# A change to a kernel

A Trainium2 kernel in raw Bass. Each change is traced through the code before it is run; then its result is given, and at the end why.

## The inputs

The reference program's inputs, by name, type and shape:

~~~text
dense_ctx: float32 [512, 16]
ids: int32 [512, 32]
tbl_0: float32 [125000, 32]
tbl_1: float32 [125000, 32]
tbl_2: float32 [1250, 32]
tbl_3: float32 [125000, 32]
tbl_4: float32 [1250, 32]
tbl_5: float32 [1250, 32]
tbl_6: float32 [1000, 32]
tbl_7: float32 [1250, 32]
tbl_8: float32 [1000, 32]
tbl_9: float32 [12500, 32]
tbl_10: float32 [1250, 32]
tbl_11: float32 [125000, 32]
tbl_12: float32 [1000, 32]
tbl_13: float32 [125000, 32]
tbl_14: float32 [125000, 32]
tbl_15: float32 [125000, 32]
tbl_16: float32 [1000, 32]
tbl_17: float32 [1000, 32]
tbl_18: float32 [12500, 32]
tbl_19: float32 [1000, 32]
tbl_20: float32 [1250, 32]
tbl_21: float32 [1000, 32]
tbl_22: float32 [1000, 32]
tbl_23: float32 [1000, 32]
tbl_24: float32 [1000, 32]
tbl_25: float32 [1000, 32]
tbl_26: float32 [1250, 32]
tbl_27: float32 [12500, 32]
tbl_28: float32 [1250, 32]
tbl_29: float32 [1000, 32]
tbl_30: float32 [1000, 32]
tbl_31: float32 [1250, 32]
W_top1: float32 [272, 512]
b_top1: float32 [512]
W_top2: float32 [512, 256]
b_top2: float32 [256]
W_top3: float32 [256, 1]
L0_rec_W0: float32 [1024, 128]
L0_rec_W1: float32 [4096, 128]
~~~

## The kernel

This version passes the check below. Parts that the changes do not touch are left out, as marked.

~~~python
from contextlib import ExitStack
import concourse.bass as bass
from concourse import mybir
FP32 = mybir.dt.float32
INT32 = mybir.dt.int32
ALU = mybir.AluOpType
ACT = mybir.ActivationFunctionType
P = 128
B, F, D = 512, 32, 32
J = 128
CTX = 16
N1, N2 = 512, 256
T = B // P
Q = P // D
G = P // Q
HALF = F // 2
F4 = F // 4
BANK = 512
NEAR_PAIRS = 2 * F4 * (F4 - 1)
NEAR = NEAR_PAIRS + HALF
SQ = F4 * F4
FAR = 2 * SQ
PAIRS = NEAR + FAR
CROSS = HALF * HALF
LW = SQ + CROSS + HALF + SQ
WIDE = F + HALF
SIDE = P // 2
TWO = Q // 2
QUAD = BANK // P
QPC = 2
GC = QPC * QUAD
X = GC * Q
CT = P // X
NC = T * CT
SLOTS = 2
KEPT = 2 * CT
HPB = BANK // J
NF, NN = HALF // HPB, F // HPB
SQUARED = F4
M1, M2 = N1 // P, N2 // P
def build(nc, dense_ctx, ids, table, starts, w_top1, b_top1, w_top2, b_top2, w_top3, w0, w1, out):
    with ExitStack() as ctx:
        def sbuf(name, shape, dt=FP32):
            return ctx.enter_context(nc.sbuf_tensor(name, shape, dt))
        def sem(name):
            return ctx.enter_context(nc.semaphore(name))
# ... lines 47 to 49 left out
        one = sbuf("one", [1, 1])
        rows = sbuf("rows", [P, CT, GC * D])
        stems = sbuf("stems", [P, SLOTS, GC, SIDE])
        blocks = sbuf("blocks", [P, SLOTS, GC, TWO, F])
        pairs = sbuf("pairs", [P, SLOTS, GC, PAIRS])
        w1_sb = sbuf("w1_sb", [P, F, J])
        w0_sb = sbuf("w0_sb", [P, F4, J])
        w_near = sbuf("w_near", [P, NEAR])
        w_rest = sbuf("w_rest", [P, LW])
        v_near = sbuf("v_near", [P, F, J])
        v_far = sbuf("v_far", [P, HALF, J])
        v_square = sbuf("v_square", [P, SQUARED, J])
        moved_near = sbuf("moved_near", [P, F, NEAR])
        moved_far = sbuf("moved_far", [P, HALF, P])
        moved_square = sbuf("moved_square", [P, SQUARED, F // SQUARED, F])
        ident = sbuf("ident", [P, P])
        fold = sbuf("fold", [P, X])
        w0_space = sbuf("w0_space", [P, 2 * F * F])
        w0_rows = w0_space[:, 0:F * F].rearrange("p (k j) -> p k j", j=J)
        w0_flat = w0_space[:, F * F:2 * F * F]
        w0_t = w0_flat.rearrange("p (a c) -> p a c", a=F)
        left_space = sbuf("left_space", [P, F * LW])
        left = left_space[:, 0:F * LW]
        near_first = sbuf("near_first", [P, CT * F * X])
        w1_flat = w1_sb[:, :, :].rearrange("p h j -> p (h j)")
        def chunks(flat, start, rows):
            return [flat[:, start + n * rows * X:start + (n + 1) * rows * X].rearrange("p (h x) -> p h x", x=X)
                    for n in range(CT)]
        near_t = chunks(near_first, 0, F) + chunks(left_space, 0, F)
        far_t = chunks(w0_space, 0, HALF) + chunks(left_space, F * P, HALF)
        at = (F + HALF) * P
        field_t = chunks(w1_flat, 0, F4) + chunks(left_space, at, F4)
        square_t = chunks(w1_flat, F4 * P, SQUARED) + chunks(left_space, at + F4 * P, SQUARED)
        at += (F4 + SQUARED) * P
        inter = left_space[:, at:at + 2 * P].rearrange("p (k x) -> p k x", k=2)
        at += 2 * P
        hid1 = left_space[:, at:at + M1 * P].rearrange("p (m x) -> p m x", m=M1)
        at += M1 * P
        hid2 = left_space[:, at:at + M2 * P].rearrange("p (m x) -> p m x", m=M2)
        at += M2 * P
        parts = left_space[:, at:at + 2 * J].rearrange("p (k j) -> p k j", k=2)
        top1 = sbuf("top1", [P, 2, N1])
        top1_ctx = sbuf("top1_ctx", [CTX + 1, N1])
# ... lines 93 to 98 left out
        psum = ctx.enter_context(nc.psum_tensor("psum", [P, 8, BANK], FP32))
        WIDE_COL = BANK // 2
        near_bank = [psum[:, n, :].rearrange("p (x h) -> p h x", h=F) for n in range(2)]
        far_bank = psum[:, 2:4, 0:WIDE_COL].rearrange("p r (x h) -> p h r x", h=HALF)
        wide_bank = psum[:, 2:4, WIDE_COL:BANK].rearrange("p r (x k f) -> p k f r x", k=F // F4, f=F4)
        def side_of(sums, side):
            return sums.rearrange("p f (r s x) -> p s f r x", r=2, s=QPC)[:, side]
        ps_parts = psum[:, 4, 0:2 * J].rearrange("p (k j) -> p k j", k=2)
        ps_x = psum[:, 5, 0:2 * P].rearrange("p (k x) -> p k x", k=2)
# ... lines 108 to 114 left out
        turned = [psum[:, 7, n * GC * F:(n + 1) * GC * F] for n in range(SLOTS)]
        def view(flat, start, *dims):
            return bass.AP(flat.tensor, flat.offset + start, [flat.ap[0], *dims])
        def left_at(h, a, c):
            a, c = min(a, c), max(a, c)
            if a < HALF <= c:
                return h * LW + SQ + a * HALF + c - HALF
            if c < HALF:
                return h * LW + a * F4 + c - F4
            return h * LW + SQ + CROSS + HALF + (a - HALF) * F4 + c - HALF - F4
        def others(quarter):
            half = quarter // 2
            return ((4 * half + 1 - quarter) * F4, F4), ((1 - half) * HALF, HALF)
        def near_row(s, quarter, i):
            return 4 * sum(F4 - r for r in range(1, s)) + quarter * (F4 - s) + i
# ... lines 130 to 168 left out
        far_formed = sem("far_formed")
        near_formed = sem("near_formed")
        near_saved = sem("near_saved")
        far_saved = sem("far_saved")
        fields_saved = sem("fields_saved")
        squares_saved = sem("squares_saved")
        parts_summed = sem("parts_summed")
        parts_saved = sem("parts_saved")
        x_summed = sem("x_summed")
        x_saved = sem("x_saved")
        h1_summed = sem("h1_summed")
        h1_ready = sem("h1_ready")
        h2_summed = sem("h2_summed")
        h2_ready = sem("h2_ready")
        y_summed = sem("y_summed")
        y_saved = sem("y_saved")
        y_stored = sem("y_stored")
        block = ctx.enter_context(nc.Block())
        w0_v = w0.rearrange("(r f c) j -> r c f j", r=Q, f=F4)
        FAR_AT, SQUARE_AT, NEAR_AT = NN, NN + NF, NN + NF + SQUARED // HPB
        STARTS = [start_row[:, :, f] for f in range(F)]
        def v_bank(n):
            return 4 + n % 3
        @block.sync
        def _(sp):
            sp.dma_start(ids_sb[:, :], ids).then_inc(ids_loaded, 16)
            for n in range(2):
                part = slice(n * QUAD, (n + 1) * QUAD)
                sp.dma_start(w0_rows[:, part, :], w0.rearrange("(k p) j -> p k j", p=P)[:, part, :]
                             ).then_inc(w0_loaded[n], 16)
            sp.dma_start(dense[:, :, :], dense_ctx.rearrange("(t p) c -> p t c", p=P)).then_inc(dense_loaded, 16)
            w1_v = w1.rearrange("(h m) j -> m h j", m=J)
            for n in range(4):
                part = slice(n * F4, (n + 1) * F4)
                sp.dma_start(w1_sb[:, part, :], w1_v[:, part, :]).then_inc(w1_loaded[n], 16)
            for r in range(Q):
                sp.dma_start(w0_sb[r * F:(r + 1) * F, :, :], w0_v[r]).then_inc(w0_packed, 16)
            with nc.allow_non_contiguous_dma(reason="a few hundred biases"):
                for dst, src in (
                    (top1[:, :, :], w_top1[0:2 * J, :].rearrange("(k p) n -> p k n", p=P)),
                    (top1_ctx[0:CTX, :], w_top1[2 * J:2 * J + CTX, :]),
                    (top1_ctx[CTX:CTX + 1, :], b_top1.unsqueeze(0)),
                    (top2[:, :, :], w_top2.rearrange("(k p) n -> p k n", p=P)),
                    (top3[:, :], w_top3.rearrange("(k p) n -> p (k n)", p=P)),
                    (bias2[:, :], b_top2.rearrange("(k p) -> p k", p=P)),
                ):
                    sp.dma_start(dst, src).then_inc(tower_loaded, 16)
            sp.wait_ge(y_saved, T)
            sp.dma_start(out.rearrange("b o -> o b"), y_row[:, :]).then_inc(y_stored, 16)
            sp.wait_ge(y_stored, 16)
        @block.gpsimd
        def _(pool):
            for f in range(F // 2, F):
                last = nc.gpsimd.memset(STARTS[f], float(starts[f]))
            last.then_inc(starts_set, 1)
            nc.gpsimd.memset(ident[:, :], 0.0).then_inc(ident_cleared, 1)
            pool.wait_ge(ident_cleared, 1)
            nc.gpsimd.affine_select(out=ident[:, :], in_=ident[:, :], compare_op=ALU.not_equal, fill=1.0,
                                    base=0, pattern=[[-1, P]], channel_multiplier=1).then_inc(ident_ready, 1)
            pool.wait_ge(idx_ready, 1)
            for c in range(NC):
                if c >= CT:
                    pool.wait_ge(rows_turned, c - CT + 1)
                for j in range(GC):
                    g = c * GC + j
                    pool.indirect_dma_start(rows[:, c % CT, j * D:(j + 1) * D], None, table,
                                            bass.IndirectOffsetOnAxis(idx[:, g:g + 1], 0)
                                            ).then_inc(gathered[c % CT], 16)
        @block.vector
        def _(dve):
# ... lines 239 to 241 left out
            last.then_inc(starts_set, 1)
            nc.vector.memset(blocks[:, :, :, :, :], 0.0).then_inc(blocks_cleared, 1)
            nc.vector.memset(dense_t[:, :, :], 1.0).then_inc(ones_set, 1)
            dve.wait_ge(starts_turned, 1)
            dve.wait_ge(ids_loaded, 16)
            nc.vector.tensor_scalar(idx[:, :], ids_sb[:, :], ps_start, None, ALU.add).then_inc(idx_ready, 1)
            nc.vector.memset(stems[:, :, :, WIDE:SIDE], 0.0).then_inc(stems_cleared, 1)
            dve.wait_ge(w0_turned, 2)
            nc.vector.tensor_copy(w0_flat[:, BANK:2 * BANK], psum[:, 5, :]).then_inc(w0_t_saved, 1)
            dve.wait_ge(w0_t_saved, 2)
            swapped = w0_t.rearrange("p a c -> p c a")
            for at, first, second in ((0, (0, F4), (F4, HALF)), (SQ, (0, HALF), (HALF, F)),
# ... lines 254 to 256 left out
                nc.vector.tensor_tensor(w_rest[:, at:at + n].rearrange("p (a c) -> p a c", a=a.stop - a.start),
                                        w0_t[:, a, c], swapped[:, a, c], ALU.add)
            nc.vector.tensor_copy(w_rest[:, SQ + CROSS:SQ + CROSS + HALF],
                                  w0_flat[:, HALF * (F + 1):F * F:F + 1]).then_inc(w_rest_ready, 1)
            nc.vector.tensor_copy(w_near[:, NEAR_PAIRS:NEAR], w0_flat[:, 0:HALF * F:F + 1])
            for s in range(1, F4):
                n, start = F4 - s, near_row(s, 0, 0)
                steps = (F4 * (F + 1), 4), (F + 1, n)
                last = nc.vector.tensor_tensor(w_near[:, start:start + 4 * n].rearrange("p (u i) -> p u i", u=4),
                                               view(w0_flat, s, *steps), view(w0_flat, s * F, *steps), ALU.add)
            last.then_inc(w_near_ready, 1)
            near_flat = moved_near[:, :, :].rearrange("p h r -> p (h r)")
            for s in range(1, F4):
                nc.vector.memset(view(near_flat, near_row(s, 0, 0), (F4 * NEAR + F4 - s, 4), (NEAR, F4),
                                      (1, F4 - s)), 0.0)
            last = nc.vector.memset(view(near_flat, NEAR_PAIRS, (F4 * NEAR + F4, 2), (NEAR, F4), (1, F4)), 0.0)
            last.then_inc(near_cleared, 1)
            nc.vector.memset(moved_square[:, :, :, HALF:F], 0.0).then_inc(square_cleared, 1)
            dve.wait_ge(ident_ready, 1)
            nc.vector.tensor_reduce(fold[:, :], ident[:, :].rearrange("p (u x) -> p x u", x=X),
                                    mybir.AxisListType.X, ALU.add).then_inc(fold_ready, 1)
            def left_view(h, a, c, steps):
                here = left_at(h, a, c)
                return view(left, here, *((left_at(h + x, a + y, c + z) - here, n) for (x, y, z), n in steps))
            def form_moved_far(half):
                i, j, c = half * HALF, half * HALF + F4, (1 - half) * HALF
                for n in range(2):
                    dst = moved_far[:, n * F4:(n + 1) * F4, half * SQ:(half + 1) * SQ].rearrange(
                        "p h (i j) -> p h i j", i=F4)
                    last = nc.vector.tensor_tensor(
                        dst,
                        left_view(i, j, c + n * F4, (((0, 0, 1), F4), ((1, 0, 0), F4), ((0, 1, 0), F4))),
                        left_view(j, i, c + n * F4, (((0, 0, 1), F4), ((0, 1, 0), F4), ((1, 0, 0), F4))), ALU.add)
                last.then_inc(moved_far_ready, 1)
            def add_own_far(half):
                dve.wait_ge(moved_far_ready, half + 1)
                i, h = half * HALF, (1 - half) * HALF
                for n in range(2):
                    cols = moved_far[:, n * F4:(n + 1) * F4, half * SQ:(half + 1) * SQ]
                    last = nc.vector.tensor_tensor(
                        cols, cols, left_view(h + n * F4, i, i + F4, (((1, 0, 0), F4), ((0, 0, 1), SQ))), ALU.add)
                last.then_inc(own_far_added, 1)
            def form_moved_near(quarter):
                for s in range(1, F4):
                    n, row = F4 - s, near_row(s, quarter, 0)
                    i, j = quarter * F4, quarter * F4 + s
                    for c, nc_ in others(quarter):
                        last = nc.vector.tensor_tensor(
                            moved_near[:, c:c + nc_, row:row + n],
                            left_view(i, j, c, (((0, 0, 1), nc_), ((1, 1, 0), n) if n > 1 else ((0, 0, 0), 1))),
                            left_view(j, i, c, (((0, 0, 1), nc_), ((1, 1, 0), n) if n > 1 else ((0, 0, 0), 1))),
                            ALU.add)
                return last
            def form_moved_near_squares():
                for quarter in range(2):
                    row, i = NEAR_PAIRS + quarter * F4, quarter * F4
                    for c, n in others(quarter):
                        last = nc.vector.tensor_copy(moved_near[:, c:c + n, row:row + F4],
                                                     left_view(i, i, c, (((0, 0, 1), n), ((1, 1, 0), F4))))
                return last
            def add_own_squares():
                dve.wait_ge(squares_copied, 1)
                for quarter in (2, 3):
                    for h, n in others(quarter):
                        cols = moved_square[:, :, h // SQUARED:(h + n) // SQUARED,
                                            (quarter - 2) * F4:(quarter - 1) * F4].rearrange("p f r i -> p r f i")
                        i = quarter * F4
                        last = nc.vector.tensor_tensor(
                            cols, cols, left_view(i, i, h, (((0, 0, SQUARED), n // SQUARED), ((0, 0, 1), SQUARED),
                                                            ((1, 1, 0), F4))), ALU.add)
                last.then_inc(moved_square_ready, 1)
            def add_moved(k):
                dve.wait_ge(v_saved, k + 1)
                dve.wait_ge(v_turned, k + 1)
                v = v_near[:, k * HPB:(k + 1) * HPB, :].rearrange("p h j -> p (h j)")
                nc.vector.tensor_tensor(v, v, psum[:, v_bank(NEAR_AT + k), :], ALU.add).then_inc(v_added, 1)
            def turn_rows(c):
                dve.wait_ge(gathered[c % CT], (c // CT + 1) * GC * 16)
                if c >= SLOTS:
                    dve.wait_ge(products_ready, c - SLOTS + 1)
                    dve.wait_ge(blocks_ready, c - SLOTS + 1)
                    dve.wait_ge(near_formed, c - SLOTS + 1)
                nc.vector.transpose(stems[:, c % SLOTS, :, 0:F], rows[:, c % CT, :]).then_inc(stems_ready, 1)
                nc.vector.transpose(turned[c % SLOTS], rows[:, c % CT, :]).then_inc(rows_turned, 1)
            def form_products(c):
                dve.wait_ge(rows_turned, c + 1)
                dve.wait_ge(stems_ready, c + 1)
                own = pairs[:, c % SLOTS, :, :]
                by_quarter = turned[c % SLOTS].rearrange("p (g u f) -> p g u f", g=GC, u=4)
                fields = stems[:, c % SLOTS, :, 0:F].rearrange("p g (u f) -> p g u f", u=4)
                for s in range(1, F4):
                    n, start = F4 - s, near_row(s, 0, 0)
                    nc.vector.tensor_tensor(own[:, :, start:start + 4 * n].rearrange("p g (u i) -> p g u i", u=4),
                                            by_quarter[:, :, :, 0:n], fields[:, :, :, s:F4], ALU.mult)
                shape = [P, GC, F4, F4]
                for half in range(2):
                    start = NEAR + half * SQ
                    last = nc.vector.tensor_tensor(
                        own[:, :, start:start + SQ].rearrange("p g (i j) -> p g i j", i=F4),
                        by_quarter[:, :, 2 * half, :].unsqueeze(3).to_broadcast(shape),
                        fields[:, :, 2 * half + 1, :].unsqueeze(2).to_broadcast(shape), ALU.mult)
                last.then_inc(products_ready, 1)
            def save_far(c):
                if c >= KEPT:
                    dve.wait_ge(parts_summed, c - KEPT + 1)
                dve.wait_ge(far_formed, c + 1)
                for side in range(QPC):
                    fields = side_of(field_t[c % KEPT], side)
                    for k in range(F // F4):
                        last = nc.vector.tensor_copy(fields[k * F:(k + 1) * F],
                                                     wide_bank[side * SIDE:side * SIDE + F, k])
                last.then_inc(fields_saved, 1)
                dve.wait_ge(squares_saved, c + 1)
                nc.vector.tensor_copy(far_t[c % KEPT].rearrange("p h (r x) -> p h r x", r=2), far_bank
                                      ).then_inc(far_saved, 1)
            turn_rows(0)
            form_products(0)
            dve.wait_ge(near_cleared, 1)
            dve.wait_ge(left_saved, F // 4)
            form_moved_far(0)
            for quarter in range(2):
                form_moved_near(quarter)
            form_moved_near_squares().then_inc(moved_near_ready, 1)
            turn_rows(1)
            form_products(1)
            dve.wait_ge(left_saved, F // 2 * 3 // 4)
            form_moved_near(2)
            dve.wait_ge(left_saved, F // 2)
            form_moved_far(1)
            add_own_far(0)
            add_own_far(1)
            form_moved_near(3).then_inc(moved_near_ready, 1)
            add_own_squares()
            save_far(0)
            turn_rows(2)
            form_products(2)
            save_far(1)
            for k in range(NN):
                add_moved(k)
            for c in range(3, NC):
                save_far(c - 1)
                turn_rows(c)
                form_products(c)
            save_far(NC - 1)
        @block.scalar
        def _(act):
            def form_blocks(c):
                act.wait_ge(stems_ready, c + 1)
                if c >= SLOTS:
                    act.wait_ge(near_formed, c - SLOTS + 1)
                slot = c % SLOTS
                fields = stems[:, slot, :, 0:F]
                nc.scalar.activation(stems[:, slot, :, F:WIDE], fields[:, :, HALF:F], ACT.Square)
                yield
                nc.scalar.activation(pairs[:, slot, :, NEAR_PAIRS:NEAR], fields[:, :, 0:HALF], ACT.Square)
                if c == 0:
                    act.wait_ge(blocks_cleared, 1)
                    act.wait_ge(stems_cleared, 1)
                for q in range(Q):
                    yield
                    own = slice(q * D, (q + 1) * D)
                    last = nc.scalar.copy(blocks[own, slot, :, q % TWO, :], fields[own, :, :])
                last.then_inc(blocks_ready, 1)
                yield
            def save_v(n, dst):
                act.wait_ge(v_formed, n + 1)
                nc.scalar.copy(dst.rearrange("p h j -> p (h j)"), psum[:, v_bank(n), :]).then_inc(v_saved, 1)
            def save_near(c):
                if c >= KEPT:
                    act.wait_ge(parts_summed, c - KEPT + 1)
                act.wait_ge(far_formed, c + 1)
                for side in range(QPC):
                    squares = side_of(square_t[c % KEPT], side)
                    for k in range(F // F4):
                        last = nc.scalar.copy(squares[k * F:(k + 1) * F],
                                              wide_bank[side * SIDE + F:(side + 1) * SIDE, k])
                last.then_inc(squares_saved, 1)
                act.wait_ge(near_formed, c + 1)
                for r in range(2):
                    nc.scalar.copy(near_t[c % KEPT][:, :, r * X // 2:(r + 1) * X // 2], near_bank[r]
                                   ).then_inc(near_saved, 1)
            def save_parts(c):
                act.wait_ge(parts_summed, c + 1)
                if c:
                    act.wait_ge(x_summed, c)
                nc.scalar.copy(parts, ps_parts).then_inc(parts_saved, 1)
            def save_x(t):
                act.wait_ge(x_summed, (t + 1) * CT)
                nc.scalar.copy(inter, ps_x).then_inc(x_saved, 1)
            def tower_step(k, t):
                if k == 0:
                    act.wait_ge(h1_summed, t + 1)
                    nc.scalar.activation(hid1, ps_h1, ACT.Relu).then_inc(h1_ready, 1)
                if k == 1:
                    act.wait_ge(h2_summed, t + 1)
                    for m in range(M2):
                        last = nc.scalar.activation(hid2[:, m, :], ps_h2[:, m, :], ACT.Relu,
                                                    bias=bias2[:, m:m + 1])
                    last.then_inc(h2_ready, 1)
                if k == 2:
                    act.wait_ge(y_summed, t + 1)
                    nc.scalar.copy(y_row[:, t * P:(t + 1) * P], ps_y).then_inc(y_saved, 1)
            act.wait_ge(w0_turned, 1)
            nc.scalar.copy(w0_flat[:, 0:BANK], psum[:, 4, :]).then_inc(w0_t_saved, 1)
            act.wait_ge(dense_turned, 1)
            act.wait_ge(ones_set, 1)
            nc.scalar.copy(dense_t[0:CTX, :, :].rearrange("p t x -> p (t x)"), psum[0:CTX, 6, :]
                           ).then_inc(dense_saved, 1)
            pieces = form_blocks(0)
            for k in range(F // 2):
                act.wait_ge(left_formed, k + 1)
                b = 2 * (k % 2)
                nc.scalar.copy(left[:, 2 * k * LW:2 * (k + 1) * LW].rearrange("p (h w) -> p h w", h=2),
# ... lines 470 to 472 left out
            for _ in pieces:
                pass
            act.wait_ge(left_saved, F // 2)
            act.wait_ge(square_cleared, 1)
            nc.scalar.copy(moved_square[:, :, :, 0:HALF].rearrange("p f r i -> p r f i"),
                           view(left, SQ + CROSS, (SQUARED * LW, F // SQUARED), (LW, SQUARED), (1, HALF))
                           ).then_inc(squares_copied, 1)
            pieces = form_blocks(1)
            for k in range(NN):
                save_v(k, v_near[:, k * HPB:(k + 1) * HPB, :])
                next(pieces, None)
            for _ in pieces:
                pass
            save_near(0)
            for k in range(NF):
                save_v(FAR_AT + k, v_far[:, k * HPB:(k + 1) * HPB, :])
            for _ in form_blocks(2):
                pass
            save_near(1)
            for k in range(SQUARED // HPB):
                save_v(SQUARE_AT + k, v_square[:, k * HPB:(k + 1) * HPB, :])
            act.wait_ge(tower_loaded, 16 * 6)
            for c in range(CT - 1, NC):
                k = c - 3 if c < KEPT else c - 2
                t, step = divmod(c - KEPT + 1, CT)
                save_near(c - 1)
                if c in (KEPT - 1, NC - 1):
                    if c == KEPT - 1:
                        save_x(t)
                    save_parts(k)
                    tower_step(0, t)
                    if c == NC - 1:
                        tower_step(1, t)
                    k += 1
                for _ in form_blocks(c):
                    pass
                if c > KEPT and k % CT == 0:
                    save_x(k // CT - 1)
                save_parts(k)
                if KEPT - 1 < c < NC - 1 and step < 3:
                    tower_step(step, t)
            save_near(NC - 1)
            tower_step(2, T - 2)
            save_parts(NC - 1)
            save_x(T - 1)
            for half in range(2):
                act.wait_ge(h1_summed, T + half)
                m = half * M1 // 2
                nc.scalar.activation(hid1[:, m:m + M1 // 2, :],
                                     psum[:, (6, 0)[half], 0:M1 // 2 * P].rearrange("p (m x) -> p m x", x=P),
                                     ACT.Relu).then_inc(h1_ready, 1)
            for m in range(M2):
                act.wait_ge(h2_summed, T + m)
                nc.scalar.activation(hid2[:, m, :], last_h2[m], ACT.Relu, bias=bias2[:, m:m + 1]
                                     ).then_inc(h2_ready, 1)
            act.wait_ge(y_summed, T)
            nc.scalar.copy(y_row[:, (T - 1) * P:T * P], last_y).then_inc(y_saved, 1)
        @block.tensor
        def _(pe):
            def mm(*args, **kw):
                return nc.tensor.matmul(*args, **kw)
            def form_chunk(c):
                pe.wait_ge(blocks_ready, c + 1)
                pe.wait_ge(products_ready, c + 1)
                slot = c % SLOTS
                halves = [slice(n * SIDE, (n + 1) * SIDE) for n in range(2)]
                if c:
                    pe.wait_ge(fields_saved, c)
                    pe.wait_ge(squares_saved, c)
                    pe.wait_ge(far_saved, c)
                for n in range(QUAD):
                    for side, columns in enumerate(halves):
                        for r, own in enumerate(halves):
                            g = side * QUAD + n
                            mm(psum[columns, 2 + r, WIDE_COL + n * SIDE:WIDE_COL + (n + 1) * SIDE],
                               stems[own, slot, g, :], blocks[own, slot, g, :, :].rearrange("p q h -> p (q h)"),
                               start=True, stop=True, tile_position=(own.start, columns.start))
                for g in range(GC):
                    for half, columns in enumerate(halves):
                        other = slice((1 - half) * HALF, (2 - half) * HALF)
                        for r, own in enumerate(halves):
                            last = mm(psum[columns, 2 + r, g * F:(g + 1) * F],
                                      pairs[own, slot, g, NEAR + half * SQ:NEAR + (half + 1) * SQ],
                                      blocks[own, slot, g, :, other], start=True, stop=True,
                                      tile_position=(own.start, columns.start))
                last.then_inc(far_formed, 1)
                if c:
                    pe.wait_ge(near_saved, c * 2)
                for g in range(GC):
                    for columns in halves:
                        for r, own in enumerate(halves):
                            last = mm(psum[columns, r, g * SIDE:(g + 1) * SIDE], pairs[own, slot, g, columns],
                                      blocks[own, slot, g, :, :].rearrange("p q h -> p (q h)"),
                                      start=True, stop=True, tile_position=(own.start, columns.start))
                last.then_inc(near_formed, 1)
            def wait_bank(n):
                if n >= 3:
                    if n - 3 < NEAR_AT:
                        pe.wait_ge(v_saved, n - 2)
                    else:
                        pe.wait_ge(v_added, n - 2 - NEAR_AT)
            def turn(n, columns, done):
                wait_bank(n)
                for i, rows_ in enumerate(columns):
                    last = nc.tensor.transpose(psum[:, v_bank(n), i * J:(i + 1) * J], rows_, ident[:, :])
                last.then_inc(done, 1)
            def sum_chunk(c):
                kept = c % KEPT
                if c:
                    pe.wait_ge(parts_saved, c)
                pe.wait_ge(far_saved, c + 1)
                pe.wait_ge(near_saved, (c + 1) * 2)
                pe.wait_ge(fields_saved, c + 1)
                pe.wait_ge(squares_saved, c + 1)
                terms = [(1, far_t[kept][:, h, :], v_far[:, h, :]) for h in range(HALF)]
                terms += [(0, field_t[kept][:, f, :], w0_sb[:, f, :]) for f in range(F4)]
                terms += [(1, square_t[kept][:, f, :], v_square[:, f, :]) for f in range(SQUARED)]
                terms += [(1, near_t[kept][:, h, :], v_near[:, h, :]) for h in range(F)]
                for n, (k, sums, v) in enumerate(terms):
                    part = slice(n % Q * X, (n % Q + 1) * X)
                    last = mm(ps_parts[part, k, :], sums, v, start=n < Q, stop=True, skip_group_check=True)
                last.then_inc(parts_summed, 1)
            def add_parts(c):
                t, i = c // CT, c % CT
                pe.wait_ge(parts_saved, c + 1)
                if c == 0:
                    pe.wait_ge(fold_ready, 1)
                if t and i == 0:
                    pe.wait_ge(x_saved, t)
                for k in range(2):
                    last = mm(ps_x[:, k, i * X:(i + 1) * X], parts[:, k, :], fold[:, :], start=True, stop=True)
                last.then_inc(x_summed, 1)
            def tower_step(k, t):
                if k == 0:
                    if t:
                        pe.wait_ge(y_saved, t)
                    for m in range(M1):
                        mm(ps_h1[:, m, :], top1_ctx[:, m * P:(m + 1) * P], dense_t[:, t, :],
                           start=m == 0, stop=False, skip_group_check=True)
                    pe.wait_ge(x_saved, t + 1)
                    for m in range(M1):
                        for i in range(2):
                            last = mm(ps_h1[:, m, :], top1[:, i, m * P:(m + 1) * P], inter[:, i, :],
                                      start=False, stop=i == 1, skip_group_check=True)
                    last.then_inc(h1_summed, 1)
                if k == 1:
                    pe.wait_ge(h1_ready, t + 1)
                    for m in range(M2):
                        for i in range(M1):
                            last = mm(ps_h2[:, m, :], top2[:, i, m * P:(m + 1) * P], hid1[:, i, :],
                                      start=i == 0, stop=i == M1 - 1)
                    last.then_inc(h2_summed, 1)
                if k == 2:
                    pe.wait_ge(h2_ready, t + 1)
                    for i in range(M2):
                        last = mm(ps_y, top3[:, i:i + 1], hid2[:, i, :], start=i == 0, stop=i == M2 - 1)
                    last.then_inc(y_summed, 1)
# ... lines 630 to 657 left out
            for k in range(NN):
                wait_bank(k)
                mm(psum[:, v_bank(k), :], w_near[:, :], w1_sb[:, k * HPB:(k + 1) * HPB, :],
                   start=True, stop=True).then_inc(v_formed, 1)
            pe.wait_ge(left_saved, F // 2)
            form_chunk(0)
# ... lines 664 to 667 left out
            pe.wait_ge(moved_square_ready, 1)
            for k in range(SQUARED // HPB):
                turn(SQUARE_AT + k, [moved_square[:, f, :, :].rearrange("p r i -> p (r i)")
                                     for f in range(k * HPB, (k + 1) * HPB)], v_formed)
            pe.wait_ge(moved_near_ready, 2)
            for k in range(NN):
                turn(NEAR_AT + k, [moved_near[:, h, :] for h in range(k * HPB, (k + 1) * HPB)], v_turned)
            form_chunk(2)
            pe.wait_ge(tower_loaded, 16 * 6)
            pe.wait_ge(w0_packed, 16 * Q)
            pe.wait_ge(v_added, NN)
            pe.wait_ge(v_saved, NEAR_AT)
            for c in range(CT - 1, NC):
                k = c - 3 if c < KEPT else c - 2
                t, step = divmod(c - KEPT + 1, CT)
                if k:
                    add_parts(k - 1)
                sum_chunk(k)
                if c >= KEPT - 1 and step < 3:
                    tower_step(step, t)
                if c in (KEPT - 1, NC - 1):
                    add_parts(k)
                    if c == NC - 1:
                        tower_step(1, t)
                    sum_chunk(k + 1)
                form_chunk(c)
            add_parts(NC - 2)
            tower_step(2, T - 2)
            sum_chunk(NC - 1)
            add_parts(NC - 1)
            pe.wait_ge(y_saved, T - 1)
            for m in range(M1):
                mm(last_h1[m], top1_ctx[:, m * P:(m + 1) * P], dense_t[:, T - 1, :],
                   start=m % (M1 // 2) == 0, stop=False, skip_group_check=True)
            pe.wait_ge(x_saved, T)
            for m in range(M1):
                for i in range(2):
                    last = mm(last_h1[m], top1[:, i, m * P:(m + 1) * P], inter[:, i, :],
                              start=False, stop=i == 1, skip_group_check=True)
                if (m + 1) % (M1 // 2) == 0:
                    last.then_inc(h1_summed, 1)
            for i in range(M1):
                if i % (M1 // 2) == 0:
                    pe.wait_ge(h1_ready, T + i // (M1 // 2))
                for m in range(M2):
                    last = mm(last_h2[m], top2[:, i, m * P:(m + 1) * P], hid1[:, i, :],
                              start=i == 0, stop=i == M1 - 1)
                    if i == M1 - 1:
# ... lines 716 to 720 left out
def kernel(**inputs):
# ... lines 722 to 726 left out
    def dram(name):
        a = np.ascontiguousarray(inputs[name])
        arrays["in_" + name] = a
        return nc.dram_tensor("in_" + name, a.shape, mybir.dt.from_np(a.dtype), kind="ExternalInput").ap()
# ... lines 731 to 738 left out
    out = nc.dram_tensor("out", (B, 1), FP32, kind="ExternalOutput").ap()
# ... lines 740 to 744 left out
~~~

## The check

Each version is built for the chip and then run in the instruction-level simulator with its race detector on. The run must end, and the outputs must be finite and agree with the reference within bounds. A version can fail by a data race, a semaphore race, a deadlock, NaN or inf, wrong values, a read of memory that it has not written, or a refusal by the build. The simulator fills memory that was never written with NaN and refuses most reads of bytes that still belong to an earlier tile.

## Change 1, to the kernel above

~~~diff
--- before.py
+++ after.py
@@ -33,7 +33,9 @@
 CT = P // X
 NC = T * CT
 SLOTS = 2
-KEPT = 2 * CT
+X2 = 2 * X
+NP = NC // 2
+KEPT = CT
 HPB = BANK // J
 NF, NN = HALF // HPB, F // HPB
 SQUARED = F4
@@ -64,22 +66,25 @@
         moved_square = sbuf("moved_square", [P, SQUARED, F // SQUARED, F])
         ident = sbuf("ident", [P, P])
         fold = sbuf("fold", [P, X])
+        fold2 = sbuf("fold2", [P, X2])
         w0_space = sbuf("w0_space", [P, 2 * F * F])
         w0_rows = w0_space[:, 0:F * F].rearrange("p (k j) -> p k j", j=J)
         w0_flat = w0_space[:, F * F:2 * F * F]
         w0_t = w0_flat.rearrange("p (a c) -> p a c", a=F)
         left_space = sbuf("left_space", [P, F * LW])
         left = left_space[:, 0:F * LW]
-        near_first = sbuf("near_first", [P, CT * F * X])
+        near_first = sbuf("near_first", [P, KEPT * F * X])
         w1_flat = w1_sb[:, :, :].rearrange("p h j -> p (h j)")
-        def chunks(flat, start, rows):
-            return [flat[:, start + n * rows * X:start + (n + 1) * rows * X].rearrange("p (h x) -> p h x", x=X)
-                    for n in range(CT)]
-        near_t = chunks(near_first, 0, F) + chunks(left_space, 0, F)
-        far_t = chunks(w0_space, 0, HALF) + chunks(left_space, F * P, HALF)
+        def couples(flat, start, rows):
+            return [flat[:, start + n * rows * X2:start + (n + 1) * rows * X2].rearrange("p (h x) -> p h x", x=X2)
+                    for n in range(KEPT // 2)]
+        near_t = couples(near_first, 0, F) + couples(left_space, 0, F)
+        far_t = couples(w0_space, 0, HALF) + couples(left_space, F * P, HALF)
         at = (F + HALF) * P
-        field_t = chunks(w1_flat, 0, F4) + chunks(left_space, at, F4)
-        square_t = chunks(w1_flat, F4 * P, SQUARED) + chunks(left_space, at + F4 * P, SQUARED)
+        field_t = couples(w1_flat, 0, F4) + couples(left_space, at, F4)
+        square_t = couples(w1_flat, F4 * P, SQUARED) + couples(left_space, at + F4 * P, SQUARED)
+        def chunk_of(sums, c):
+            return sums[c // 2 % KEPT][:, :, c % 2 * X:(c % 2 + 1) * X]
         at += (F4 + SQUARED) * P
         inter = left_space[:, at:at + 2 * P].rearrange("p (k x) -> p k x", k=2)
         at += 2 * P
@@ -187,6 +192,14 @@
         w0_v = w0.rearrange("(r f c) j -> r c f j", r=Q, f=F4)
         FAR_AT, SQUARE_AT, NEAR_AT = NN, NN + NF, NN + NF + SQUARED // HPB
         STARTS = [start_row[:, :, f] for f in range(F)]
+        def sums_in_turn(c):
+            if c < 5:
+                return c - 3, c - 2
+            if c < NC - 2:
+                return c // 2 + (c + 1) % 2, c // 2 + 1
+            return c - NC + 2 + NP - 1, c - NC + 2 + NP
+        def tower_in_turn(c):
+            return {6: 0, 8: 1, 12: 2}.get(c)
         def v_bank(n):
             return 4 + n % 3
         @block.sync
@@ -274,6 +287,8 @@
             nc.vector.memset(moved_square[:, :, :, HALF:F], 0.0).then_inc(square_cleared, 1)
             dve.wait_ge(ident_ready, 1)
             nc.vector.tensor_reduce(fold[:, :], ident[:, :].rearrange("p (u x) -> p x u", x=X),
+                                    mybir.AxisListType.X, ALU.add)
+            nc.vector.tensor_reduce(fold2[:, :], ident[:, :].rearrange("p (u x) -> p x u", x=X2),
                                     mybir.AxisListType.X, ALU.add).then_inc(fold_ready, 1)
             def left_view(h, a, c, steps):
                 here = left_at(h, a, c)
@@ -357,18 +372,17 @@
                         fields[:, :, 2 * half + 1, :].unsqueeze(2).to_broadcast(shape), ALU.mult)
                 last.then_inc(products_ready, 1)
             def save_far(c):
-                if c >= KEPT:
-                    dve.wait_ge(parts_summed, c - KEPT + 1)
+                if c // 2 >= KEPT:
+                    dve.wait_ge(parts_summed, c // 2 - KEPT + 1)
                 dve.wait_ge(far_formed, c + 1)
+                nc.vector.tensor_copy(chunk_of(far_t, c).rearrange("p h (r x) -> p h r x", r=2), far_bank
+                                      ).then_inc(far_saved, 1)
                 for side in range(QPC):
-                    fields = side_of(field_t[c % KEPT], side)
+                    fields = side_of(chunk_of(field_t, c), side)
                     for k in range(F // F4):
                         last = nc.vector.tensor_copy(fields[k * F:(k + 1) * F],
                                                      wide_bank[side * SIDE:side * SIDE + F, k])
                 last.then_inc(fields_saved, 1)
-                dve.wait_ge(squares_saved, c + 1)
-                nc.vector.tensor_copy(far_t[c % KEPT].rearrange("p h (r x) -> p h r x", r=2), far_bank
-                                      ).then_inc(far_saved, 1)
             turn_rows(0)
             form_products(0)
             dve.wait_ge(near_cleared, 1)
@@ -393,11 +407,11 @@
             save_far(1)
             for k in range(NN):
                 add_moved(k)
+            save_far(2)
             for c in range(3, NC):
-                save_far(c - 1)
                 turn_rows(c)
                 form_products(c)
-            save_far(NC - 1)
+                save_far(c)
         @block.scalar
         def _(act):
             def form_blocks(c):
@@ -422,26 +436,26 @@
                 act.wait_ge(v_formed, n + 1)
                 nc.scalar.copy(dst.rearrange("p h j -> p (h j)"), psum[:, v_bank(n), :]).then_inc(v_saved, 1)
             def save_near(c):
-                if c >= KEPT:
-                    act.wait_ge(parts_summed, c - KEPT + 1)
-                act.wait_ge(far_formed, c + 1)
+                if c // 2 >= KEPT:
+                    act.wait_ge(parts_summed, c // 2 - KEPT + 1)
+                act.wait_ge(near_formed, c + 1)
+                near = chunk_of(near_t, c)
+                for r in range(2):
+                    nc.scalar.copy(near[:, :, r * X // 2:(r + 1) * X // 2], near_bank[r]).then_inc(near_saved, 1)
+                act.wait_ge(far_saved, c + 1)
                 for side in range(QPC):
-                    squares = side_of(square_t[c % KEPT], side)
+                    squares = side_of(chunk_of(square_t, c), side)
                     for k in range(F // F4):
                         last = nc.scalar.copy(squares[k * F:(k + 1) * F],
                                               wide_bank[side * SIDE + F:(side + 1) * SIDE, k])
                 last.then_inc(squares_saved, 1)
-                act.wait_ge(near_formed, c + 1)
-                for r in range(2):
-                    nc.scalar.copy(near_t[c % KEPT][:, :, r * X // 2:(r + 1) * X // 2], near_bank[r]
-                                   ).then_inc(near_saved, 1)
-            def save_parts(c):
-                act.wait_ge(parts_summed, c + 1)
-                if c:
-                    act.wait_ge(x_summed, c)
+            def save_parts(n):
+                act.wait_ge(parts_summed, n + 1)
+                if n:
+                    act.wait_ge(x_summed, n)
                 nc.scalar.copy(parts, ps_parts).then_inc(parts_saved, 1)
             def save_x(t):
-                act.wait_ge(x_summed, (t + 1) * CT)
+                act.wait_ge(x_summed, (t + 1) * 2 if t < T - 1 else NP + 1)
                 nc.scalar.copy(inter, ps_x).then_inc(x_saved, 1)
             def tower_step(k, t):
                 if k == 0:
@@ -492,28 +506,21 @@
             for k in range(SQUARED // HPB):
                 save_v(SQUARE_AT + k, v_square[:, k * HPB:(k + 1) * HPB, :])
             act.wait_ge(tower_loaded, 16 * 6)
-            for c in range(CT - 1, NC):
-                k = c - 3 if c < KEPT else c - 2
-                t, step = divmod(c - KEPT + 1, CT)
-                save_near(c - 1)
-                if c in (KEPT - 1, NC - 1):
-                    if c == KEPT - 1:
-                        save_x(t)
-                    save_parts(k)
-                    tower_step(0, t)
-                    if c == NC - 1:
-                        tower_step(1, t)
-                    k += 1
-                for _ in form_blocks(c):
-                    pass
-                if c > KEPT and k % CT == 0:
-                    save_x(k // CT - 1)
-                save_parts(k)
-                if KEPT - 1 < c < NC - 1 and step < 3:
-                    tower_step(step, t)
-            save_near(NC - 1)
-            tower_step(2, T - 2)
-            save_parts(NC - 1)
+            for _ in form_blocks(3):
+                pass
+            for c in range(3, NC):
+                save_near(c)
+                if c < NC - 1:
+                    for _ in form_blocks(c + 1):
+                        pass
+                first, last = sums_in_turn(c)
+                for n in range(first, last):
+                    save_parts(n)
+                t = tower_in_turn(c)
+                if t is not None:
+                    save_x(t)
+                    for step in range(3):
+                        tower_step(step, t)
             save_x(T - 1)
             for half in range(2):
                 act.wait_ge(h1_summed, T + half)
@@ -576,31 +583,42 @@
                 for i, rows_ in enumerate(columns):
                     last = nc.tensor.transpose(psum[:, v_bank(n), i * J:(i + 1) * J], rows_, ident[:, :])
                 last.then_inc(done, 1)
-            def sum_chunk(c):
-                kept = c % KEPT
-                if c:
-                    pe.wait_ge(parts_saved, c)
+            def sum_chunks(n):
+                if n:
+                    pe.wait_ge(parts_saved, n)
+                if n < NP - 1:
+                    c, width, own = 2 * n + 1, X2, slice(0, X2)
+                else:
+                    c, width = NC - 2 + n - (NP - 1), X
+                    own = slice(c % 2 * X, (c % 2 + 1) * X)
+                kept = c // 2 % KEPT
+                def sum_terms(k, sums, weights, at):
+                    for f in range(weights.shape[1]):
+                        part = (at + f) * width % P
+                        last = mm(ps_parts[part:part + width, k, :], sums[kept][:, f, own], weights[:, f, :],
+                                  start=(at + f) * width < P, stop=True, skip_group_check=True)
+                    return last
                 pe.wait_ge(far_saved, c + 1)
+                sum_terms(1, far_t, v_far, 0)
                 pe.wait_ge(near_saved, (c + 1) * 2)
+                sum_terms(1, near_t, v_near, HALF)
                 pe.wait_ge(fields_saved, c + 1)
+                sum_terms(0, field_t, w0_sb, HALF + F)
                 pe.wait_ge(squares_saved, c + 1)
-                terms = [(1, far_t[kept][:, h, :], v_far[:, h, :]) for h in range(HALF)]
-                terms += [(0, field_t[kept][:, f, :], w0_sb[:, f, :]) for f in range(F4)]
-                terms += [(1, square_t[kept][:, f, :], v_square[:, f, :]) for f in range(SQUARED)]
-                terms += [(1, near_t[kept][:, h, :], v_near[:, h, :]) for h in range(F)]
-                for n, (k, sums, v) in enumerate(terms):
-                    part = slice(n % Q * X, (n % Q + 1) * X)
-                    last = mm(ps_parts[part, k, :], sums, v, start=n < Q, stop=True, skip_group_check=True)
-                last.then_inc(parts_summed, 1)
-            def add_parts(c):
-                t, i = c // CT, c % CT
-                pe.wait_ge(parts_saved, c + 1)
-                if c == 0:
+                sum_terms(1, square_t, v_square, HALF + F + F4).then_inc(parts_summed, 1)
+            def add_parts(n):
+                pe.wait_ge(parts_saved, n + 1)
+                if n < NP - 1:
+                    t, own, adds = n // 2, slice(n % 2 * X2, (n % 2 + 1) * X2), fold2
+                else:
+                    c = NC - 2 + n - (NP - 1)
+                    t, own, adds = T - 1, slice(c % CT * X, (c % CT + 1) * X), fold
+                if n == 0:
                     pe.wait_ge(fold_ready, 1)
-                if t and i == 0:
+                if t and own.start == 0:
                     pe.wait_ge(x_saved, t)
                 for k in range(2):
-                    last = mm(ps_x[:, k, i * X:(i + 1) * X], parts[:, k, :], fold[:, :], start=True, stop=True)
+                    last = mm(ps_x[:, k, own], parts[:, k, :], adds[:, :], start=True, stop=True)
                 last.then_inc(x_summed, 1)
             def tower_step(k, t):
                 if k == 0:
@@ -677,24 +695,19 @@
             pe.wait_ge(w0_packed, 16 * Q)
             pe.wait_ge(v_added, NN)
             pe.wait_ge(v_saved, NEAR_AT)
-            for c in range(CT - 1, NC):
-                k = c - 3 if c < KEPT else c - 2
-                t, step = divmod(c - KEPT + 1, CT)
-                if k:
-                    add_parts(k - 1)
-                sum_chunk(k)
-                if c >= KEPT - 1 and step < 3:
-                    tower_step(step, t)
-                if c in (KEPT - 1, NC - 1):
-                    add_parts(k)
-                    if c == NC - 1:
-                        tower_step(1, t)
-                    sum_chunk(k + 1)
+            for c in range(3, NC):
                 form_chunk(c)
-            add_parts(NC - 2)
-            tower_step(2, T - 2)
-            sum_chunk(NC - 1)
-            add_parts(NC - 1)
+                first, last = sums_in_turn(c)
+                for n in range(first, last):
+                    if n:
+                        add_parts(n - 1)
+                    sum_chunks(n)
+                t = tower_in_turn(c)
+                if t is not None:
+                    add_parts(2 * t + 1)
+                    for step in range(3):
+                        tower_step(step, t)
+            add_parts(NP)
             pe.wait_ge(y_saved, T - 1)
             for m in range(M1):
                 mm(last_h1[m], top1_ctx[:, m * P:(m + 1) * P], dense_t[:, T - 1, :],
~~~

### Trace

1. Hunks in diff order.
   - Constants: `X2 = 64`, `NP = 8`, `KEPT` goes from 8 to 4.
   - Buffers: `fold2` [128, 64] is added. `couples` replaces `chunks`, so `near_t`, `far_t`, `field_t` and `square_t` hold chunk pairs, addressed by `chunk_of`.
   - Helpers: `sums_in_turn` and `tower_in_turn` are added.
   - Vector: a `fold2` reduction is added. `save_far` copies far first (banks 2 and 3), then the fields. `save_far(2)` moves out of the loop, which becomes turn, form, `save_far(c)`.
   - Scalar: `save_near` copies near first (banks 0 and 1), then the squares after `far_saved`. `save_parts`, `save_x` and the main loop are rewritten.
   - Tensor: `sum_chunks`, `add_parts` and the main loop are rewritten (banks 4 and 5, semaphores `parts_summed`, `parts_saved`, `x_summed`).

2. Space and indices. `couples(near_first, 0, F)` gives two views of 32*64 = 2048 columns, 4096 in total, which equals `KEPT * F * X` = 4*32*32. For `far_t`, 2*16*64 = 2048 fills `w0_space` exactly. For `field_t`, 2*8*64 = 1024 = `F4 * P`, so `square_t` starts just after it. Each list has 4 entries, and `c // 2 % KEPT` stays in 0..3. The only growth is `fold2`, 256 bytes per partition. The views fit.

3. Could the wider views overwrite weights still being read? Chunk 0 now spreads over `w0_space` columns 0..1023 and `w1_flat` columns 0..511 and 1024..1535. The writes wait on `far_formed` 1. The Tensor engine issues that after all the `w1_sb` matmuls of the `v_formed` loop, and the Trainium skill's TensorE page says matmuls start and complete in program order. Chunk 2 goes into `w0_flat`, whose printed readers are earlier Vector instructions. The pair views first reuse `left_space` for chunk 4. Nothing is lost here.

4. Bank conflict on banks 2 and 3? In the new `save_far`, the far copy reads all partitions of both banks. `save_near` reads them only after `act.wait_ge(far_saved, c + 1)`. After that the Vector fields read partitions 0-31 and 64-95, while the Scalar squares read 32-63 and 96-127. The PSUM page says different quadrants of one bank may be read together. The Tensor engine rewrites them only after `fields_saved`, `squares_saved` and `far_saved` reach c. Those waits close the question.

5. `sum_chunks` operands. Width 64 puts outputs at partitions 0 and 64, and width 32 at 0, 32, 64 and 96, all quadrant starts. With width 64, `start` is true for f = 0 and 1 of far, covering partitions 0..127. It clears the written bits of the whole bank, so k = 0 starts by overwriting. `fold2` [128, 64] sums two groups of 64 rows into 64 columns of `ps_x`. The shapes agree.

6. `fold` loses its own increment, while `fold_ready` rides on the next reduction. The Vector queue is strict FIFO, and neither reduction reads the other's output. The Tensor engine waits `fold_ready` before its first use of either.

7. Scalar program for the first chunks, by hand. The unchanged part runs `save_near(0)`, the far `save_v` calls, `form_blocks(2)`, `save_near(1)`, the square `save_v` calls, then `act.wait_ge(tower_loaded, 16 * 6)`. The new lines follow: `for _ in form_blocks(3)`, then `for c in range(3, NC): save_near(c)`. The removed loop began at `CT - 1` = 3 with `save_near(c - 1)`, which was `save_near(2)`. Is there a call for chunk 2 now? The printed calls are 0, 1, then 3 to 15, so there is none. The only omitted Scalar lines (470 to 472) lie inside the `left_formed` copy loop, long before.

8. Counts that follow. `squares_saved` is incremented once per `save_near`, so it stands at 2 after chunks 0 and 1. `near_saved` stands at 4.
   - Tensor engine: `form_chunk(2)` waits `squares_saved` 2, `far_saved` 2 and `near_saved` 4, all reachable. It raises `far_formed` and `near_formed` to 3.
   - Vector: `save_far(2)` waits `far_formed` 3 and raises `far_saved` and `fields_saved` to 3. `turn_rows(3)` waits `near_formed` 2, and `form_products(3)` finishes. `save_far(3)` then waits `far_formed` 4.
   - Scalar: `form_blocks(3)` waits `stems_ready` 4 and `near_formed` 2, and passes. `blocks_ready` becomes 4.

9. First trip of the Tensor loop: `form_chunk(3)`. `blocks_ready` 4, `products_ready` 4 and `fields_saved` 3 are met. `pe.wait_ge(squares_saved, c)` wants 3 and finds 2. The only incrementer is the Scalar `save_near`. Scalar stands in `save_near(3)` at `act.wait_ge(near_formed, c + 1)`, which wants 4. The fourth `near_formed` increment comes at the end of `form_chunk(3)`, behind the blocked wait. Each engine waits on the other. Vector waits for `far_formed` 4, and Sync waits for `y_saved` 4. No schedule gets past this, because every wait is on a fixed count.

10. Could the buffer-reuse wait release anything? At c = 3, `c // 2` is 1, below `KEPT` = 4, so `save_near(3)` reaches the `near_formed` wait directly. The cycle stands.

11. Remaining place: `sums_in_turn` against `tower_in_turn`. The sums are c=3: n=0, c=4: n=1, c=5: n=2, c=6: none, c=7: n=3, c=8: none, c=9: n=4, c=11: n=5, c=13: n=6, c=14: n=7, c=15: n=8. At c=5 the loop calls `add_parts(1)`. At c=6, t=0 calls `add_parts(2 * t + 1)` = `add_parts(1)` again. `add_parts(3)` likewise runs at c=8 and c=9, and `add_parts(5)` at c=12 and c=13.

12. Consequence of the repeat. The second `add_parts(1)` waits only for `parts_saved` 2, while Scalar's `save_parts(2)` may be writing `parts` once `x_summed` is 2. `form_chunk(6)` in between needs `blocks_ready` 7, which is raised before `save_parts(2)`, so it does not order them. That is a data race on `parts`. It also leaves `x_summed` ahead of the counts that `save_parts` and `save_x` expect. It lies at c=6, which execution cannot reach.

13. Weighing. The missing `save_near(2)` stops the Tensor and Scalar engines at c=3 on every schedule, before any sum is issued. The duplicated `add_parts` would race later but is not reached. Steps 3 and 4 found no race in chunks 0 to 2. The forecast is a deadlock: Tensor at `squares_saved` 3, Scalar at `near_formed` 4.

Verdict before the run: it deadlocks (chance of passing: 2 in 100).

### Result

The version deadlocked.

~~~text
DeadlockException: Deadlock detected!
simulate(): machine quiescent with 24 timeline(s) still parked — deadlock:
  core 0 I-1210: parked on SemWait { wait: SyncWait { sync_type: semaphore, id: 147, ant_name: Some("near_formed"), wait_mode: sem_ge_imm, wait_value: Some(4), wait_reg: None }, receive_overhead_ns: 8 }
  core 0 I-1958: parked on SemWait { wait: SyncWait { sync_type: semaphore, id: 151, ant_name: Some("squares_saved"), wait_mode: sem_ge_imm, wait_value: Some(3), wait_reg: None }, receive_overhead_ns: 12 }
  core 0 I-295: parked on SemWait { wait: SyncWait { sync_type: semaphore, id: 120, ant_name: Some("rows_turned"), wait_mode: sem_ge_imm, wait_value: Some(5), wait_reg: None }, receive_overhead_ns: 8 }
  core 0 I-71: parked on SemWait { wait: SyncWait { sync_type: semaphore, id: 161, ant_name: Some("y_saved"), wait_mode: sem_ge_imm, wait_value: Some(4), wait_reg: None }, receive_overhead_ns: 0 }
[cut]
~~~

## Trying a fix

Steps 7 to 9 found it: I-1958 is Tensor's squares_saved 3 and I-1210 Scalar's near_formed 4. The lost save_near(2) is restored before form_blocks(3). Steps 11 and 12 found the repeated add_parts; a count now issues each n once.

~~~diff
--- before.py
+++ after.py
@@ -507,4 +507,5 @@
                 save_v(SQUARE_AT + k, v_square[:, k * HPB:(k + 1) * HPB, :])
             act.wait_ge(tower_loaded, 16 * 6)
+            save_near(2)
             for _ in form_blocks(3):
                 pass
@@ -696,14 +697,18 @@
             pe.wait_ge(v_added, NN)
             pe.wait_ge(v_saved, NEAR_AT)
+            added = 0
             for c in range(3, NC):
                 form_chunk(c)
                 first, last = sums_in_turn(c)
                 for n in range(first, last):
-                    if n:
-                        add_parts(n - 1)
+                    if added < n:
+                        add_parts(added)
+                        added += 1
                     sum_chunks(n)
                 t = tower_in_turn(c)
                 if t is not None:
-                    add_parts(2 * t + 1)
+                    if added < 2 * t + 2:
+                        add_parts(added)
+                        added += 1
                     for step in range(3):
                         tower_step(step, t)
~~~

save_near(2) needs near_formed 3 and far_saved 3, both reachable, and yields squares_saved 3 and near_saved 6. The adds fall at c = 4, 5, 7, 8, 11, 12, 14, 15 and after the loop: nine, matching save_x's last count. Each precedes the next sum and its tower. The risk is a conflict in the PSUM layout left out, or a value error that the deadlock hid. A pass is likely. Chance of passing: 87 in 100.

The patched version passed the check.

The run confirms that the restored call ends the deadlock and that the patched kernel gives values within bounds in the simulator; it was not run on a chip. The patch cures the fault, keeps the change whole and adds no order beyond the missing save. It does not prove the `added` counter necessary, since no run tested that hunk alone. No further place to mend shows in the printed code.

## Why change 1 failed

The rule comes from the code: a wait for a fixed count cannot pass when the increment it lacks stands, in program order, behind a wait that needs this engine's own later increment. Before the change, the loop's first `save_near(c - 1)` at c = 3 handled chunk 2 ahead of that wait. A chip would hang too, because the counts depend on no timing (not run).

The trace in hindsight. Step 7 decided it by listing the `save_near` calls, and step 9 closed the cycle at the two waits printed. Step 3 speaks of printed readers only, and step 8 relies on `form_chunk(1)`, which likely stands in omitted lines; the parked wait for 3 on `squares_saved` agrees with step 8.

The second fault, in steps 11 and 12, holds in the code, but no run reached it. The patched version lacks it: at c = 6 its `added` is already 2, so `if added < 2 * t + 2` is false and nothing is added again. The passing run reached the later chunks and reported no conflict in the bank and reuse order of steps 3 and 4.

To carry over. When a software-pipelined loop changes from handling chunk c - 1 to handling chunk c, list the chunks each engine handles before and inside the loop, and compare every semaphore's total with the first wait inside the loop. Where a drain call is added beside a regular one, list its arguments too, so that none runs twice.
